# A change to a kernel

A Trainium2 kernel in raw Bass. Each change is traced through the code before it is run; then its result is given, and at the end why.

## The inputs

From the reference program:

~~~python
kernel_name = 'mk_adaln_d1_jaxref_r4_e0b12a'
_drawn_inputs = setup_inputs
def setup_inputs(seed: int=0):
    np.random.seed(seed)
    _w = jnp.asarray
    def _L0_attn_setup():
        import jax, jax.numpy as jnp
        import numpy as np
        key = jax.random.key(seed)
        k1, k2, k3 = jax.random.split(key, 3)
        N, S, D = (8, 512, 256)
        x = jax.random.normal(k1, (N, S, D), dtype=jnp.float32)
        std = np.sqrt(2.0 / D).astype(np.float32)
        w_lhs = jax.random.normal(k2, (1, 1, D), dtype=jnp.float32) * std
        w_rhs = jax.random.normal(k3, (1, 1, D), dtype=jnp.float32) * std
        return {'x': x, 'w_lhs': w_lhs, 'w_rhs': w_rhs}
    _L0_attn_in = _L0_attn_setup()
    def _L0_ffn_setup():
        import jax, jax.numpy as jnp
        import numpy as np
        HIDDEN = 256
        INTER = 1024
        key = jax.random.key(seed)
        k1, k2, k3, k4, k5 = jax.random.split(key, 5)
        hidden_states = jax.random.normal(k1, (4, 512, HIDDEN), dtype=jnp.float32)
        W1 = jax.random.normal(k2, (HIDDEN, INTER), dtype=jnp.float32) * (1.0 / np.sqrt(HIDDEN))
        b1 = jax.random.normal(k3, (INTER,), dtype=jnp.float32) * 0.02
        W2 = jax.random.normal(k4, (INTER, HIDDEN), dtype=jnp.float32) * (1.0 / np.sqrt(INTER))
        b2 = jax.random.normal(k5, (HIDDEN,), dtype=jnp.float32) * 0.02
        return {'hidden_states': hidden_states, 'W1': W1, 'b1': b1, 'W2': W2, 'b2': b2}
    _L0_ffn_in = _L0_ffn_setup()
    _L0_c = _w((lambda *s: np.random.randn(*s).astype(np.float32) * 0.05)(8, 256))
    _L0_wmod = _w((lambda *s: np.random.randn(*s).astype(np.float32) * 0.05)(256, 6 * 256) * 256 ** (-0.5))
    _d = {'L0_attn_x': _L0_attn_in['x'], 'L0_attn_w_lhs': _L0_attn_in['w_lhs'], 'L0_attn_w_rhs': _L0_attn_in['w_rhs'], 'L0_ffn_W1': _L0_ffn_in['W1'], 'L0_ffn_b1': _L0_ffn_in['b1'], 'L0_ffn_W2': _L0_ffn_in['W2'], 'L0_ffn_b2': _L0_ffn_in['b2'], 'L0_c': _L0_c, 'L0_wmod': _L0_wmod}
    _x0 = _d['L0_attn_x']
    _d['L0_attn_x'] = jax.random.normal(jax.random.fold_in(jax.random.key(seed), 1), (8, 1024, 256), dtype=_x0.dtype)
    del _x0
    return _d
def setup_inputs(seed=0):
    import zlib
    import numpy as np
    out = dict(_drawn_inputs(seed))
    spreads = {}
    factors = {'L0_attn_w_lhs': 8.0, 'L0_attn_w_rhs': 8.0, 'L0_ffn_b1': 8.0, 'L0_ffn_b2': 8.0}
    for name, (base, spread) in spreads.items():
        noise = np.random.default_rng([zlib.crc32(name.encode()), seed]).standard_normal(out[name].shape)
        drawn = base * np.exp(spread * noise) if base else spread * noise
        out[name] = jnp.asarray(drawn.astype(out[name].dtype))
    for name, factor in factors.items():
        out[name] = (out[name] * factor).astype(out[name].dtype)
    return out
~~~

## The kernel

This version passes the check below. Parts that the changes do not touch are left out, as marked.

~~~python
from contextlib import ExitStack
import concourse.bass as bass
from concourse import mybir
F32 = mybir.dt.float32
F32R = mybir.dt.float32r
ALU = mybir.AluOpType
ACT = mybir.ActivationFunctionType
AX = mybir.AxisListType
P = 128
EPS = 1e-5
BEFORE_STEPS = {
    "pe": """
        MA.0+ T0.0+ MF.1+ MF.0+ SA.0+ T0.1+
    """,
    "act": """
        MA.0+ T0.0+ T0.1+
    """,
    "dve": """
        L1.0+ SI.0+ N0.0+ L1.1+ T0.0+ N0.1+ T0.1+
    """,
    "pool": """
        L1.0+ N0.0+ L1.1+ N0.1+
    """,
    "sp": """
    """,
}
FIRST_STEPS = {
    "pe": """
        MF.2 MF.3 SC.0 SC.1 MD.0 SC.2 SC.3 SC.4 SC.5 MB.0 SC.6 SC.7 AU.0 AU.1 AV.0 WR.0 AV.1 MB.1 AV.2 AV.3 AV.4
        AV.5 AV.6 AV.7 TP.0
    """,
    "act": """
        WS.0 N1.0+ EU.0 EU.1 EU.2 EX.0 MC.0 EU.3 L1.0+ EX.1 EX.2 TH.0+ EX.3 N1.1+ EX.4 EX.5 RL.0+ EX.6 N2.0
        EX.7 TH.1+ RL.1+ T2.0
    """,
    "dve": """
        MF.0 WQ.0 SC.0 SC.1 L1.0+ SC.2 GA.0 SC.3 BH.0+ SC.4 SC.5 SU.0 SU.1 SC.6 SC.7 SU.2 SB.0 SB.1 SU.3 SB.2
        L1.1+ AV.0 SB.3 SB.4 AV.1 AV.2 BH.1+ SB.5 AV.3 TH.0+ SB.6 AV.4 SB.7 XG.0 AV.5 AV.6 TH.1+ AV.7 XG.1
        T2.0 VO.0
    """,
    "pool": """
        L1.0+ WS.0 XC.0 WQ.0 L1.1+ XC.1 XC.2 XC.3 L2.0 L2.1
    """,
    "sp": """
        GB.0 SH.0+ AM.0 XT.1+ RH.0+ SH.1+ RH.1+ X0.0+
    """,
}
SECOND_STEPS = {
    "pe": """
        SC.0 SC.1 F.0- SC.2 F.1- SC.3 F.2- SC.4 SC.5 G.0- F.3- F.4- SC.6 F.5- G.1- G.2- SC.7 F.6- G.3- F.7-
        G.4- G.5- G.6- G.7- F.8- F.9- F.10- G.8- F.11- AV.0 AV.1 F.12- F.13- G.9- AV.2 G.10- G.11- F.14- AV.3
        F.15- AV.4 AV.5 G.12- G.13- AV.6 AV.7 G.14- G.15-
    """,
    "act": """
        N2.1- VN.0 F.0- F.1- V.0 F.2- VN.1 F.3- T2.1- F.4- N1.0+ F.5- F.6- V.1 F.7- L1.0+ MP.0 F.8- F.9- EX.0
        SM.0 EX.1 SM.1 F.10- EX.2 F.11- N1.1+ EX.3 SM.2 TH.0+ F.12- MP.1 SM.3 F.13- EX.4 SM.4 EX.5 SM.5 TH.1+
        N2.0 EX.6 SM.6 EX.7 SM.7 F.14- F.15- MC.0 RL.0+ RL.1+ T2.0
    """,
    "dve": """
        SC.0 XG.2- B2.1- SC.1 XG.3- VL.0 SC.2 SC.3 ST.0 V.0 QT.0 SC.4 ST.1 VL.1 L1.0+ SC.5 ST.2 ST.3 T2.1-
        SC.6 SC.7 QT.1 MX.0 V.1 BH.0+ VP.0+ OUT.0- SB.0 SB.1 L1.1+ SB.2 SM.0 SM.1 SB.3 MX.1 MX.2 AV.0 AV.1
        SM.2 BH.1+ AV.2 XG.0 SB.4 SB.5 SM.3 TH.0+ SM.4 AV.3 SB.6 SM.5 AV.4 SB.7 B2.0 AV.5 SM.6 TH.1+ SM.7 AV.6
        AV.7 XG.1 OUT.1- T2.0
    """,
    "pool": """
        F.0- F.1- F.2- F.3- L1.0+ XC.0 F.4- XC.1 F.5- F.6- F.7- F.8- XC.2 F.9- L1.1+ F.10- F.11- L2.0 F.12-
# ... lines 67 to 73 left out
STEPS = {
# ... lines 75 to 99 left out
LAST_STEPS = {
# ... lines 101 to 124 left out
AFTER_STEPS = {
# ... lines 126 to 142 left out
class Phase:
    def __init__(self, orders, which, turn_base):
        suffixes = {"-": "prev", "+": "next"}
        self.steps = {}
        for engine, order in orders.items():
            self.steps[engine] = []
            for step in order.split():
                if suffixes.get(step[-1], "this") in which:
                    kind, number = step.rstrip("+-").split(".")
                    self.steps[engine].append((kind, int(number)))
        self.has = which
        self.turn_base = turn_base
        self.turns = [step for step in self.steps["dve"] if step[0] in ("TH", "T2")]
    def turn(self, b, kind, n):
        return self.turn_base(b) + self.turns.index((kind, n))
def phases(NB):
    made = {}
    def add(name, which, turn_base, steps):
        made[name] = Phase(steps, which, turn_base)
        return len(made[name].turns)
# ... lines 163 to 170 left out
def block_kernel(nc, x, w_lhs, w_rhs, W1, b1, W2, b2, cT, wmod, out):
    NB, ROWS, D = x.shape
    FF = W1.shape[1]
    T = ROWS // P
    DK = D // P
    FT = FF // P
    HR = ROWS // 2
    HT = T // 2
    QP = 32
    Q = P // QP
    RING = 3
    VW = D + 2
    VP = D + 4
    assert T == 8 and DK == 2 and FT == 8 and HR == 512 and NB >= 4
    NF = 2 * FT
    first_col = [P * j for j in range(T)]
    first_col[3], first_col[7] = 2 * P, 6 * P
    QCOLS = [(0, 1, 2), (1, 2, 3), (2, 3), (0, 3)]
    UPPER, TURNS = 26, 6
    PACKED = [0, 3, 6, 8]
    MAX_ORDER = [3, 0, 1, 2]
    PH = phases(NB)
    x_rows = x.rearrange("b (h t p) d -> b h p t d", p=P, h=2)
    out_rows = out.rearrange("b (h t p) d -> b h p t d", p=P, h=2)
    mod_rows = nc.dram_tensor("mod_rows", [NB, 4, D], F32, kind="Internal").ap()
    score_blocks = nc.dram_tensor("score_blocks", [2, P, Q * 2 * P], F32, kind="Internal").ap()
    quarter_blocks = nc.dram_tensor("quarter_blocks", [2, P, Q * TURNS * QP], F32, kind="Internal").ap()
    max_rows = nc.dram_tensor("max_rows", [2, P, HT], F32, kind="Internal").ap()
    block_rows = nc.dram_tensor("block_rows", [P, D * HT], F32, kind="Internal").ap()
    with ExitStack() as ctx:
        sb = lambda name, shape, dt=F32: ctx.enter_context(nc.sbuf_tensor(name, shape, dt))
        psum = lambda name, shape: ctx.enter_context(nc.psum_tensor(name, shape, F32))
        sem = lambda name: ctx.enter_context(nc.semaphore(name))
        ident = sb("ident", [P, P])
        W1hi, W1lo = sb("W1hi", [P, DK, FF], F32R), sb("W1lo", [P, DK, FF], F32R)
        W2hi, W2lo = sb("W2hi", [P, FT, D], F32R), sb("W2lo", [P, FT, D], F32R)
# ... lines 207 to 210 left out
        attn_mod, gb_b2, gb_all = sb("attn_mod", [P, 2, D]), sb("gb_b2", [P, D]), sb("gb_all", [P, D])
        S = sb("S", [P, T, ROWS])
# ... lines 213 to 219 left out
        with nc.sbuf_tensor("W1_sb", [P, DK, FF], F32) as W1_sb, nc.sbuf_tensor("W2_sb", [P, FT, D], F32) as W2_sb:
            pass
        with nc.sbuf_tensor("stage", [P, 2, Q, HT, 2, QP], F32) as stage, \
                nc.sbuf_tensor("stage_lr", [P, T, P], F32) as stage_lr, nc.sbuf_tensor("soft", [P, RING, T, P], F32) as soft:
            stage_q = [q.rearrange("p a b -> p (a b)")[:, 0:Q * TURNS * QP] for q in (soft[:, RING - 1], stage_lr[:])]
        Phi, Plo = sb("Phi", [P, RING, T, P], F32R), sb("Plo", [P, RING, T, P], F32R)
        with nc.sbuf_tensor("L_first", [P, DK, ROWS], F32) as L_first, nc.sbuf_tensor("R_first", [P, DK, ROWS], F32) as R_first:
# ... lines 227 to 229 left out
        with nc.sbuf_tensor("V_unsplit", [P, T, 2 * VP], F32) as V_unsplit:
            V_first = V_unsplit[:, :, VP:VP + VW]
        V = sb("V", [P, T, 2 * VP], F32R)
        sb("behind_V", [P, 96])
        x_cur = sb("x_cur", [P, T, D])
        x_mlp = sb("x_mlp", [P, T, D])
        ln_v, ln_t = sb("ln_v", [P, HT, D]), sb("ln_t", [P, HT, D])
# ... lines 237 to 245 left out
        mv2, nm2, rs2 = sb("mv2", [P, T, 2]), sb("nm2", [P, T]), sb("rs2", [P, T])
# ... lines 247 to 265 left out
        col = [psum("col0", [P, HR]), psum("col1", [P, HR])]
# ... lines 267 to 282 left out
        scale_mod_in, shift_mod_in, gb_b2_in, gb_in = sem("scale_mod_in"), sem("shift_mod_in"), sem("gb_b2_in"), sem("gb_in")
# ... lines 284 to 287 left out
        modT_mm, mod_mm, mod_step = sem("modT_mm"), sem("mod_mm"), sem("mod_step")
# ... lines 289 to 301 left out
        blocks_done, blocks_stored, turned, feat_mod = sem("blocks_done"), sem("blocks_stored"), sem("turned"), sem("feat_mod")
# ... lines 303 to 305 left out
        xc_done, xg_done = sem("xc_done"), sem("xg_done")
        ln1_stats, ln1_mv, ln1_eps, ln1_rstd, ln1_done = sem("ln1_stats"), sem("ln1_mv"), sem("ln1_eps"), sem("ln1_rstd"), sem("ln1_done")
        ln1_power, ln2_power = sem("ln1_power"), sem("ln2_power")
        ln2_eps, ln2_rstd, ln2_done = sem("ln2_eps"), sem("ln2_rstd"), sem("ln2_done")
# ... lines 310 to 317 left out
        def wait(eng, semaphore, value):
            if not (isinstance(value, int) and value <= 0):
                eng.wait_ge(semaphore, value)
        def wait_apart(eng, semaphore, value):
            eng.wait_ge(semaphore, value)
            eng.sem_inc(passed, 1)
        def over_batches(eng, part):
            part(-1, PH["before"])
            part(0, PH["first"])
            part(1, PH["second"])
            with eng.Fori(2, NB - 1) as b:
                part(b, PH["middle"])
            part(NB - 1, PH["last"])
            part(NB, PH["after"])
        block = ctx.enter_context(nc.Block())
        @block.sync
        def _(sp):
# ... lines 335 to 351 left out
            def store_blocks(turn):
                sp.wait_ge(blocks_done, turn + 1)
                sp.dma_start(block_rows, blocks[:]).then_inc(blocks_stored, 16)
            def load_turned(turn, without_dma):
                sp.wait_ge(blocks_stored, 16 * (turn - without_dma) + 16)
                for q in range(Q):
                    cols = slice(q * DK * P, (q + 1) * DK * P)
                    sp.dma_start(blocks[q * QP:(q + 1) * QP, :].rearrange("a (i f) -> a i f", i=Q),
                                 block_rows[:, cols].rearrange("(i a) f -> a i f", a=QP)).then_inc(turned, 16)
            def part(b, ph):
                f = b - 1
                for kind, n in ph.steps["sp"]:
# ... lines 364 to 410 left out
                    elif kind == "XT":
                        if n == 1 and ph is not PH["first"]:
                            sp.wait_ge(v_ln, HT * (2 * b + 1))
                        else:
                            sp.wait_ge(blocks_done, ph.turn(b, "TH", 0) + 1 if n == 1 else ph.turn(b, "T2", 1) + 1)
                        sp.dma_start(ln_t[:], x_rows[b + 1, n]).then_inc(ln1_in, 16)
                    elif kind == "X1":
                        sp.wait_ge(xg_done, T // 2 * b)
                        sp.dma_start(x_cur[:, HT:T, :], x_rows[b, 1]).then_inc(x_in[1], 16)
                    elif kind == "X0":
                        sp.wait_ge(xg_done, T // 2 * b + 2)
                        if ph is PH["first"]:
                            sp.wait_ge(ln2_done, 1)
                        sp.dma_start(x_cur[:, 0:HT, :], x_rows[b + 1, 0]).then_inc(x_in[0], 16)
                    elif kind == "O0":
                        sp.wait_ge(out_done, 4 * f + 2)
                        sp.dma_start(out_rows[f, 0], x_mlp[:, 0:HT, :]).then_inc(stored[0], 16)
                    elif kind == "OT":
                        sp.wait_ge(tile_out if n < HT - 1 else last_out, n + 1 if n < HT - 1 else 1)
                        sp.dma_start(out_rows[f, 1][:, n, :], x_mlp[:, HT + n, :]).then_inc(stored[1], 16)
                    elif kind == "O1":
                        if ph is PH["after"]:
# ... lines 433 to 435 left out
                        sp.dma_start(out_rows[f, 1][:, 2 * n:2 * n + 2, :],
                                     x_mlp[:, HT + 2 * n:HT + 2 * n + 2, :]).then_inc(stored[1], 16)
            part(0, PH["first"])
            part(1, PH["second"])
# ... lines 440 to 446 left out
        def _(pe):
            def wmod_part(kk, m, start, width):
                staged, at = (wmod_a, m * D) if m < 2 else (wmod_b, (m - 2) * D)
                return staged[:, kk, at + start:at + start + width]
            def keep_busy(count):
                for _ in range(count):
                    nc.tensor.matmul(score[0][:, 0:P], ident[:], ident[:], start=True, stop=True)
            def modulation_by_feature(part, modT):
                for k in range(DK):
                    for kk in range(DK):
                        last = nc.tensor.matmul(modT[:, k * NB:(k + 1) * NB], wmod_part(kk, part, k * P, P), siluT[:, kk, :],
                                                start=(kk == 0), stop=(kk == DK - 1))
                return last
            def part(b, ph):
                f = b - 1
                def second_layer(i):
# ... lines 463 to 465 left out
                    if i == 0:
                        pe.wait_ge(xg_done, T // 2 * f + T // 2)
                    elif it == 0 and apart:
                        pe.wait_ge(av_read, T * NB)
# ... lines 470 to 484 left out
                for kind, n in ph.steps["pe"]:
# ... lines 486 to 542 left out
                        if it == 0:
                            pe.wait_ge(feat_done, DK * (ph.turn_base(b) + half))
                        pe.wait_ge(col_read, NF * f + n + 1)
                        tile, cols = slice(it * P, (it + 1) * P), slice(half * HR, (half + 1) * HR)
                        for kk in range(DK):
                            nc.tensor.matmul(col[n % 2][:], W1hi[:, kk, tile], h2hi[:, kk, cols], start=(kk == 0), stop=False)
                            nc.tensor.matmul(col[n % 2][:], W1hi[:, kk, tile], h2lo[:, kk, cols], start=False, stop=False)
                            last = nc.tensor.matmul(col[n % 2][:], W1lo[:, kk, tile], h2hi[:, kk, cols], start=False, stop=(kk == DK - 1))
                        last.then_inc(col_done, 1)
                    elif kind == "G":
                        second_layer(n)
                    elif kind == "GT":
                        pe.wait_ge(hid_lo_done, NF * f + NF - 1)
                        pe.wait_ge(hid_hi_done, NF * f + NF)
                        for t in range(HT):
                            o, cols = last_acc[t], slice(t * P, (t + 1) * P)
                            for i in (NF - 2, NF - 1):
                                slot, it = i % RING, i % FT
                                nc.tensor.matmul(o, hid_hi[:, slot, cols], W2hi[:, it, :], start=False, stop=False, skip_group_check=True)
                                nc.tensor.matmul(o, hid_hi[:, slot, cols], W2lo[:, it, :], start=False, stop=False, skip_group_check=True)
                                if i == NF - 1 and t == 0:
                                    pe.wait_ge(last_lo_done, 1)
                                last = nc.tensor.matmul(o, hid_lo[:, slot, cols], W2hi[:, it, :], start=False, stop=(it == FT - 1), skip_group_check=True)
                            last.then_inc(tile_done, 1)
                    elif kind == "MA":
                        pe.wait_ge(pool_const, 2)
                        keep_busy(16)
                        pe.wait_ge(silu_step, 1)
                        pe.wait_ge(wmod_a_in, 16)
                        for at, m in enumerate((1, 0)):
                            last = modulation_by_feature(m, mod_a_ps[:, at * DK * NB:(at + 1) * DK * NB])
                            if at == 0:
                                keep_busy(1)
                        last.then_inc(modT_mm, 1)
                        keep_busy(1)
                    elif kind == "T0":
                        pe.wait_ge(v_first[n], HT)
                        if n == 1:
                            pe.wait_ge(modT_ready, 2)
                        for kk in range(DK):
                            for t in range(HT):
                                last = nc.tensor.transpose(featT_ps[n][kk][:, t * P:(t + 1) * P], V_first[:, n * HT + t, kk * P:(kk + 1) * P], ident[:])
                            last.then_inc(featT_done, 1)
                        if n == 0:
                            keep_busy(3)
                    elif kind == "SA":
                        pe.wait_ge(l_ready, DK)
                        pe.wait_ge(r_ready, DK)
                        for kk in range(DK):
                            nc.tensor.matmul(score[0][:, 0:HR], L_first[:, kk, 0:P], R_first[:, kk, 0:HR], start=(kk == 0), stop=(kk == DK - 1))
                    elif kind == "MF":
# ... lines 594 to 597 left out
                        if n == 3:
                            last.then_inc(modT_mm, 1)
                    elif kind == "MD":
                        pe.wait_ge(row_cols_ready, 1)
                        nc.tensor.transpose(by_batch_ps, row_cols, ident[:]).then_inc(mod_mm, 1)
                    elif kind == "WR":
                        pe.wait_ge(w_ready, 2)
# ... lines 605 to 610 left out
                    elif kind == "TP":
                        pe.wait_ge(ln2_done, 1)
                        for kk in range(DK):
                            for t in range(HT):
                                last = nc.tensor.transpose(first_turn[kk][:, t * P:(t + 1) * P], ln_t[:, t, kk * P:(kk + 1) * P], ident[:])
                            last.then_inc(featT_done if kk == 0 else blocks_done, 1)
                    elif kind == "AU":
                        if n == 0:
# ... lines 619 to 640 left out
                            nc.tensor.matmul(o, Phi[:, slot, t, :], V[:, t, 0:VW], start=(t == 0), stop=False)
                            nc.tensor.matmul(o[:, 0:D], Phi[:, slot, t, :], V[:, t, VP:VP + D], start=False, stop=False)
                        pe.wait_ge(plo_done, T * (b - 1) + n + 1)
                        for t in range(T):
                            last = nc.tensor.matmul(o, Plo[:, slot, t, :], V[:, t, VP:VP + VW], start=False, stop=(t == T - 1))
                        last.then_inc(av_done, 1)
            over_batches(pe, part)
        @block.scalar
        def _(act):
            act.wait_ge(c_in, 16)
            nc.scalar.activation(sig, cT_sb, ACT.Exp, scale=-1.0).then_inc(sig_step, 1)
            act.sem_inc(col_read, 2)
            def part(b, ph):
                f = b - 1
                for kind, n in ph.steps["act"]:
                    if kind == "F":
                        act.wait_ge(col_done, NF * f + n + 1)
                        if n >= 2:
                            act.wait_ge(hid_lo_done, NF * f + n - 1)
                        nc.scalar.activation(hid[:, n % 2, :], col[n % 2][:], ACT.Relu, bias=b1T[:, n % FT:n % FT + 1]).then_inc(col_read, 1)
                        act.wait_ge(col_read, NF * f + n + 3)
                        if n >= RING:
                            act.wait_ge(acc_done, NF * f + n - RING + 1)
                        nc.scalar.activation(hid_hi[:, n % RING, :], hid[:, n % 2, :], ACT.Copy).then_inc(hid_hi_done, 1)
                    elif kind in ("TH", "T2"):
                        mod = mod_a if kind == "TH" else mod_b
                        if kind == "TH":
                            act.wait_ge(mod_a_ready, b + 1)
                        else:
                            act.wait_ge(mod_b_ready, (b if n == 0 else f) + 1)
                        turn, cols = ph.turn(b, kind, n), slice(n * HR, (n + 1) * HR)
                        by_tensor = ph is PH["first"] and kind == "T2"
                        if not by_tensor:
                            act.wait_ge(turned, 16 * Q * (turn if ph is PH["first"] else turn - 1) + 16 * Q)
                        for kk in range(DK):
                            wait(act, feat_done, DK * turn + kk - 1)
                            rows, feature = featT[:, kk, :].rearrange("p (t i r) -> p t i r", t=HT, r=QP), by_feature[:, kk]
                            if by_tensor:
                                rows, feature = featT[:, kk, :], first_turn[kk]
                                act.wait_ge(featT_done if kk == 0 else blocks_done, 2 * DK + 1 if kk == 0 else turn + 1)
                            nc.scalar.activation(rows, feature, ACT.Identity, scale=mod[:, kk:kk + 1],
                                                 bias=mod[:, DK + kk:DK + kk + 1]).then_inc(feat_mod, 1)
                            act.wait_ge(feat_mod, DK * turn + kk + 1)
                            if kind == "TH":
                                if n == 0 and kk == 0:
                                    act.wait_ge(scores_done, T * b + T)
                                if ph is PH["first"] and n == 0 and kk == 0:
                                    act.wait_ge(roots_ready, 2)
                                nc.scalar.activation(Lhi[:, kk, cols], featT[:, kk, :], ACT.Copy, scale=root[:, kk:kk + 1])
                                nc.scalar.activation(Rhi[:, kk, cols], featT[:, kk, :], ACT.Copy, scale=root_r[:, kk:kk + 1]).then_inc(feat_hi, 1)
                            else:
                                nc.scalar.activation(h2hi[:, kk, cols], featT[:, kk, :], ACT.Copy).then_inc(feat_hi, 1)
                    elif kind == "MP":
                        act.wait_ge(scores_read, T * b + HT * (n + 1))
                        act.wait_ge(max_loaded, 16 * (2 * b + n - 1))
                        nc.scalar.activation(max_ps[:, n * HR:(n + 1) * HR].rearrange("p (a r) -> p a r", a=HT), max_in[n].rearrange("p (r a) -> p a r", a=HT), ACT.Copy).then_inc(max_done, 1)
                    elif kind == "RL":
                        cols = slice(n * HR, (n + 1) * HR)
                        for kk in range(DK):
                            act.wait_ge(feat_done, DK * ph.turn(b, "TH", n) + kk + 1)
                            nc.scalar.activation(Rlo[:, kk, cols], Llo[:, kk, cols].bitcast(F32), ACT.Copy, scale=sign_r[:, kk:kk + 1]).then_inc(right_lo, 1)
                    elif kind == "WS":
                        act.wait_ge(bias_in, 32)
                        act.wait_ge(w_in, 32)
                        nc.scalar.activation(W1hi[:], W1_sb[:], ACT.Copy).then_inc(w_hi_ready, 1)
                        nc.scalar.activation(W2hi[:], W2_sb[:], ACT.Copy).then_inc(w_hi_ready, 1)
                    elif kind == "L1" and n == 0:
                        nc.scalar.activation(mod_a[:], mod_cols[:, b + 1, 0:2 * DK], ACT.Copy).then_inc(mod_a_ready, 1)
                    elif kind == "MA":
                        act.wait_ge(modT_mm, 1)
                        modT = mod_a_ps.rearrange("p (n b) -> p b n", b=NB)
                        nc.scalar.activation(mod_cols[:, :, 0:DK], modT[:, :, 0:DK], ACT.Identity, bias=1.0).then_inc(modT_ready, 1)
# ... lines 713 to 731 left out
                    elif kind == "VN":
# ... lines 733 to 735 left out
                        for t in range(HT):
                            i = n * HT + t
                            nc.scalar.activation(ln_v[:, t, :], x_cur[:, i, :], ACT.Identity, scale=rs1[:, i:i + 1], bias=nb1[:, i:i + 1]).then_inc(v_mean, 1)
                    elif kind == "V":
                        act.wait_ge(v_ln, HT * (2 * b + n - 1))
# ... lines 741 to 767 left out
                    elif kind == "N2":
                        batch = b if n == 0 else f
                        if n == 1:
                            act.wait_ge(blocks_done, ph.turn_base(b))
                        elif "next" in ph.has:
                            act.wait_ge(blocks_done, ph.turn(b, "TH", 1) + 1)
                        else:
                            act.wait_ge(blocks_done, ph.turn(b, "T2", 1) + 1)
                        act.wait_ge(ln2_rstd, 2 * batch + n + 1)
                        for t in range(HT):
                            i = n * HT + t
                            last = nc.scalar.activation(ln_t[:, t, :], x_cur[:, i, :], ACT.Identity, scale=rs2[:, i:i + 1], bias=nb2[:, i:i + 1])
                        last.then_inc(ln2_done, 1)
            over_batches(act, part)
        @block.vector
        def _(dve):
            V_ = nc.vector
# ... lines 785 to 789 left out
            def silu():
                dve.wait_ge(sig_step, 1)
                V_.tensor_scalar(sig1, sig, 1.0, None, ALU.add).then_inc(sig_step, 1)
                dve.wait_ge(sig_step, 2)
                V_.reciprocal(sig2, sig1).then_inc(sig_step, 1)
                dve.wait_ge(sig_step, 3)
                V_.tensor_tensor(siluT, cT_sb, sig2, ALU.mult).then_inc(silu_step, 1)
            def modulation_by_feature(first, modT):
                modT = modT.rearrange("p (n b) -> p b n", b=NB)
                for n in range(2):
                    V_.tensor_scalar(mod_cols[:, :, (first + n) * DK:(first + n + 1) * DK], modT[:, :, n * DK:(n + 1) * DK],
                                     1.0 - n, None, ALU.add).then_inc(modT_ready, 1)
            def gates():
                g = mod_b_ps[:, 2 * DK * NB:4 * DK * NB].rearrange("p (m k b) -> p m k b", m=2, k=DK)
# ... lines 804 to 811 left out
                ga, gb = mags[:, 0, :, :], out[:, 2, :, :]
                V_.scalar_tensor_tensor(ga, signs[:, 0, :, :], -1.0, ga, ALU.add, ALU.mult).then_inc(mod_step, 1)
                V_.scalar_tensor_tensor(gb, signs[:, 1, :, :], -1.0, mags[:, 1, :, :], ALU.add, ALU.mult).then_inc(mod_step, 1)
                dve.wait_ge(mod_step, 6)
                mod = mod_cols[:].rearrange("p b (n k) -> p n k b", k=DK)
                V_.tensor_tensor(out[:, 0, :, :], mod[:, 0, :, :], ga, ALU.mult)
                V_.tensor_tensor(out[:, 1, :, :], mod[:, 1, :, :], ga, ALU.mult)
                V_.tensor_tensor(out[:, 3, :, :], gb, b2T[:].unsqueeze(2).broadcast_to([P, DK, NB]), ALU.mult).then_inc(row_cols_ready, 1)
            def part(b, ph):
                f = b - 1
                for kind, n in ph.steps["dve"]:
                    if kind == "SC":
                        if ph is PH["first"] and n == 7:
                            dve.wait_ge(modT_mm, 1)
                        dve.wait_ge(scores_done, T * b + n + 1)
                        if ph is PH["first"]:
# ... lines 828 to 844 left out
                    elif kind == "SU":
                        if n == 0:
                            dve.wait_ge(max_done, 1)
                        tile, most = S[:, 0:HT, n * P:(n + 1) * P], first_max[0][:, n * P:(n + 1) * P].unsqueeze(1)
                        V_.tensor_tensor(tile, tile, most.broadcast_to([P, HT, P]), ALU.subtract).then_inc(sub_upper, 1)
                    elif kind == "SB" and ph is PH["first"]:
                        if n == 0:
# ... lines 852 to 855 left out
                        tile, most = S[:, rows, n * P:(n + 1) * P], first_max[n // HT][:, n % HT * P:(n % HT + 1) * P].unsqueeze(1)
                        V_.tensor_tensor(tile, tile, most.broadcast_to(list(tile.shape)), ALU.subtract).then_inc(sub_done, 1)
                    elif kind == "SB":
                        tile, h, t = soft[:, n % RING, :, :], n // HT, n % HT
# ... lines 860 to 875 left out
                        if h == 0:
                            dve.wait_ge(scores_turned[n // 2], 16 * Q * b)
                            V_.tensor_tensor(by_quarter(tile[:, HT:T]), lower[:, n // 2, :, :, n % 2, :].rearrange("p u v r -> p v u r"),
                                             by_quarter(most.broadcast_to([P, HT, P])), ALU.subtract).then_inc(sub_done, 1)
                        else:
                            V_.tensor_tensor(tile[:, 0:HT], s_upper[:, :, t, :], most.broadcast_to([P, HT, P]), ALU.subtract).then_inc(sub_done, 1)
                    elif kind == "ST":
                        dve.wait_ge(scores_read, T * b + n + 1)
# ... lines 884 to 912 left out
                    elif kind == "AV":
# ... lines 914 to 923 left out
                        if ph is PH["first"]:
                            V_.tensor_tensor(x_cur[:, n, :], product, x_cur[:, n, :], ALU.add).then_inc(av_read, 1)
                        else:
                            V_.scalar_tensor_tensor(x_cur[:, n, :], product, inv_sum[:], x_cur[:, n, :], ALU.mult, ALU.add).then_inc(av_read, 1)
                        dve.wait_ge(av_read, e)
                        V_.bn_stats(stats[:, n % HT, :], x_cur[:, n, :]).then_inc(x2_stats, 1)
                        wait_apart(dve, x2_stats, e)
                        V_.bn_aggr(mv2[:, n, :], stats[:, n % HT, :]).then_inc(x2_mv, 1)
                    elif kind == "MF":
                        dve.wait_ge(modT_mm, 2)
                        dve.wait_ge(bias_in, 32)
                        modulation_by_feature(2, mod_b_ps)
# ... lines 936 to 954 left out
                    elif kind == "N0":
                        dve.wait_ge(ln1_rstd, n + 1)
                        for i in range(n * HT, n * HT + 2):
                            V_.tensor_scalar(V_first[:, i, 0:D], x_cur[:, i, :], nm1[:, i:i + 1], rs1[:, i:i + 1], ALU.add, ALU.mult).then_inc(v_first[n], 1)
                    elif kind == "T0":
                        cols = slice(n * HR, (n + 1) * HR)
                        if n == 0:
                            dve.wait_ge(modT_ready, 2)
                            dve.wait_ge(scale_in, 32)
                            V_.tensor_tensor(mod_r[:].rearrange("p (n k) -> p n k", k=DK), mod_cols[:, 0, 0:2 * DK].rearrange("p (n k) -> p n k", k=DK),
                                             wr[:].unsqueeze(1).broadcast_to([P, 2, DK]), ALU.mult).then_inc(mod_r_ready, 1)
                            dve.wait_ge(mod_r_ready, 1)
                        for kk in (1, 0):
# ... lines 968 to 970 left out
                            V_.tensor_scalar(R_first[:, kk, cols], featT_ps[n][kk], mod_r[:, kk:kk + 1], mod_r[:, DK + kk:DK + kk + 1],
                                             ALU.mult, ALU.add).then_inc(r_ready, 1)
                    elif kind == "V":
                        tiles = slice(n * HT, (n + 1) * HT)
                        dve.wait_ge(v_hi, 2 * b + n - 1)
                        V_.tensor_tensor(V[:, tiles, 0:D], ln_v[:], V[:, tiles, VP:VP + D].bitcast(F32), ALU.subtract).then_inc(v_done, 1)
                    elif kind in ("BH", "B2"):
# ... lines 978 to 980 left out
                        else:
                            turn = ph.turn(b, "T2", n)
                            dve.wait_ge(ln2_done, 2 * (b if n == 0 else f) + n + 1)
                        wait(dve, feat_mod, DK * turn)
                        chunks = ln_t[:].rearrange("p t (k q r) -> p k t q r", k=DK, r=QP)
                        V_.transpose(by_chunk[:, 0], chunks[:, 0])
                        V_.transpose(by_chunk[:, 1], chunks[:, 1]).then_inc(blocks_done, 1)
                    elif kind in ("TH", "T2"):
                        turn, cols = ph.turn(b, kind, n), slice(n * HR, (n + 1) * HR)
                        for kk in range(DK):
                            dve.wait_ge(feat_hi, DK * turn + kk + 1)
                            if kind == "TH":
                                V_.scalar_tensor_tensor(Llo[:, kk, cols], featT[:, kk, :], root[:, kk:kk + 1],
# ... lines 994 to 1001 left out
                    elif kind == "OT":
# ... lines 1003 to 1005 left out
                        dve.wait_ge(tile_mul, HT)
                        V_.tensor_tensor(x_mlp[:, T - 1, :], ln_v[:, HT - 1, :], x_mlp[:, T - 1, :], ALU.add).then_inc(last_out, 1)
                    elif kind == "OUT":
                        if n == 0:
                            dve.wait_ge(gb_in, 16 * b)
                            dve.wait_ge(xg_done, T // 2 * b)
                        for a in range(2):
                            if a == 0:
# ... lines 1014 to 1019 left out
                            dve.wait_ge(acc_mul, 4 * f + 2 * n + a + 1)
                            V_.tensor_tensor(x_mlp[:, tiles, :], acc[:, a, :, :], x_mlp[:, tiles, :], ALU.add).then_inc(out_done, 1)
                    elif kind == "VL":
                        if n == 0:
                            dve.wait_ge(scale_mod_in, 16 * (b + 1))
                        dve.wait_ge(v_mean, HT * (b + n))
                        V_.tensor_tensor(ln_v[:], ln_v[:], attn_mod[:, 0:1, :].broadcast_to([P, HT, D]), ALU.mult).then_inc(v_ln, HT)
                    elif kind == "WQ":
                        dve.wait_ge(scale_in, 32)
                        for m, w in enumerate((wl, wr)):
                            V_.tensor_scalar(w_sign[:, m, :], w[:], 0.0, 2.0, ALU.is_ge, ALU.mult).then_inc(w_step, 1)
                            V_.tensor_scalar(w_abs[:, m, :], w[:], -1.0, None, ALU.mult).then_inc(w_step, 1)
                        dve.wait_ge(w_step, 4)
                        for m, w in enumerate((wl, wr)):
                            V_.tensor_tensor(w_abs[:, m, :], w_abs[:, m, :], w[:], ALU.max).then_inc(w_abs_ready, 1)
                        V_.tensor_scalar(w_sign[:, 0, :], w_sign[:, 0, :], -1.0, None, ALU.add).then_inc(w_step, 1)
                        dve.wait_ge(w_step, 5)
                        V_.scalar_tensor_tensor(sign_r[:], w_sign[:, 1, :], -1.0, w_sign[:, 0, :], ALU.add, ALU.mult).then_inc(w_abs_ready, 1)
                    elif kind == "VP":
                        dve.wait_ge(ln1_done, 2 * b + 1)
                        dve.wait_ge(v_done, 2 * b)
                        dve.wait_ge(scale_mod_in, 16 * (b + 2))
                        V_.tensor_tensor(ln_v[:], ln_t[:], attn_mod[:, 0:1, :].broadcast_to([P, HT, D]), ALU.mult).then_inc(v_ln, HT)
                    elif kind == "VO":
                        for half in range(2):
                            V_.memset(V[:, :, half * VP + D:half * VP + D + 1].bitcast(F32), 1.0)
                            V_.memset(V[:, :, half * VP + D + 1:half * VP + VW].bitcast(F32), 0.0)
                    elif kind == "XG":
                        batch = b if n < 2 else f
                        if n in (0, 2):
                            wait(dve, stored[n // 2], 16 * batch if n == 0 else 32 * batch + 16)
                            dve.wait_ge(gb_b2_in, 16 * (batch + 1))
                        V_.tensor_tensor(x_mlp[:, 2 * n:2 * n + 2, :], x_cur[:, 2 * n:2 * n + 2, :],
                                        gb_b2[:].unsqueeze(1).broadcast_to([P, 2, D]), ALU.add).then_inc(xg_done, 1)
            over_batches(dve, part)
        @block.gpsimd
        def _(pool):
            G = nc.gpsimd
            G.memset(ident[:], 0.0).then_inc(pool_const, 1)
            pool.wait_ge(pool_const, 1)
            G.affine_select(out=ident[:], in_=ident[:], compare_op=ALU.not_equal, fill=1.0, base=0,
                            pattern=[[-1, P]], channel_multiplier=1).then_inc(pool_const, 1)
            pool.wait_ge(const_ready, 1)
            def statistics(mv, nm, rs, nb, h, eps_done, power_done, rstd_done, count):
                tiles = slice(h * HT, (h + 1) * HT)
                G.tensor_scalar(nm[:, tiles], mv[:, tiles, 0], -1.0, 0.0, ALU.mult, ALU.add)
                G.tensor_scalar(var_eps[:], mv[:, tiles, 1], 1.0, EPS, ALU.mult, ALU.add).then_inc(eps_done, 1)
                pool.wait_ge(eps_done, count)
                G.tensor_tensor(rs[:, tiles], var_eps[:], half_power[:], ALU.pow).then_inc(power_done, 1)
                pool.wait_ge(power_done, count)
                G.tensor_tensor(nb[:, tiles], nm[:, tiles], rs[:, tiles], ALU.mult).then_inc(rstd_done, 1)
            def part(b, ph):
                f = b - 1
                for kind, n in ph.steps["pool"]:
                    if kind == "F":
                        pool.wait_ge(hid_hi_done, NF * f + n + 1)
                        G.tensor_tensor(hid_lo[:, n % RING, :], hid[:, n % 2, :], hid_hi[:, n % RING, :].bitcast(F32),
                                        ALU.subtract).then_inc(hid_lo_done, 1)
                    elif kind == "OT":
                        for t in range(HT - 1):
                            pool.wait_ge(tile_mul, t + 1)
                            G.tensor_tensor(x_mlp[:, HT + t, :], ln_v[:, t, :], x_mlp[:, HT + t, :], ALU.add).then_inc(tile_out, 1)
                    elif kind == "L1":
                        if "prev" in ph.has:
                            wait_apart(pool, v_ln, HT * (2 * b + n - 1))
                        wait_apart(pool, ln1_mv, HT * (2 * b + 3 + n))
                        statistics(mv1, nm1, rs1, nb1, n, ln1_eps, ln1_power, ln1_rstd, 2 * b + 3 + n)
                    elif kind == "L2":
                        wait_apart(pool, x2_mv, T * b + HT * (n + 1))
                        statistics(mv2, nm2, rs2, nb2, n, ln2_eps, ln2_power, ln2_rstd, 2 * b + n + 1)
                    elif kind == "N0":
                        pool.wait_ge(ln1_rstd, n + 1)
                        for i in range(n * HT + 2, (n + 1) * HT):
                            G.tensor_scalar(V_first[:, i, 0:D], x_cur[:, i, :], nm1[:, i:i + 1], rs1[:, i:i + 1], ALU.add, ALU.mult).then_inc(v_first[n], 1)
                    elif kind == "WQ":
                        pool.wait_ge(w_abs_ready, 3)
                        G.tensor_tensor(w_root[:], w_abs[:], root_power[:], ALU.pow).then_inc(w_power, 1)
                        pool.wait_ge(w_power, 1)
                        G.tensor_tensor(root[:], w_root[:, 0, :], w_root[:, 1, :], ALU.mult).then_inc(roots_ready, 1)
                        pool.wait_ge(roots_ready, 1)
                        G.tensor_tensor(root_r[:], root[:], sign_r[:], ALU.mult).then_inc(roots_ready, 1)
                    elif kind == "WS":
                        for i, (lo, hi, both) in enumerate(((W1lo, W1hi, W1_sb[:]), (W2lo, W2hi, W2_sb[:]))):
                            pool.wait_ge(w_hi_ready, i + 1)
                            chunk = lo.shape[1] // 2
                            for c in range(0, lo.shape[1], chunk):
                                for half in range(2):
                                    cols = slice(half * lo.shape[2] // 2, (half + 1) * lo.shape[2] // 2)
                                    last = G.tensor_tensor(lo[:, c:c + chunk, cols], both[:, c:c + chunk, cols], hi[:, c:c + chunk, cols].bitcast(F32), ALU.subtract)
                            last.then_inc(w_ready, 1)
                    elif kind == "XC":
                        if n == 0:
                            pool.wait_ge(shift_mod_in, 16 * (b + 1))
                        pair = x_cur[:, 2 * n:2 * n + 2, :]
                        if ph is PH["first"]:
                            pool.wait_ge(v_first[n // 2], HT)
                        else:
                            if n == 0 and ph is not PH["second"]:
                                pool.wait_ge(x_in[0], 16 * (b + 1))
                            pool.wait_ge(v_ln, HT * (2 * b + n // 2 - 1))
                        G.tensor_tensor(pair, pair, attn_mod[:, 1:2, :].broadcast_to([P, 2, D]), ALU.add).then_inc(xc_done, 1)
            over_batches(pool, part)
def kernel(L0_attn_x, L0_attn_w_lhs, L0_attn_w_rhs, L0_ffn_W1, L0_ffn_b1, L0_ffn_W2, L0_ffn_b2, L0_c, L0_wmod):
    import numpy as np
    import concourse.bacc as bacc
    from concourse.bass_utils import run_bass_kernel_spmd
    def by_feature(v):
        return np.ascontiguousarray(np.asarray(v).reshape(-1, P).T)
    arrays = {
        "x": np.ascontiguousarray(L0_attn_x),
        "w_lhs": by_feature(L0_attn_w_lhs),
        "w_rhs": by_feature(L0_attn_w_rhs),
        "W1": np.ascontiguousarray(L0_ffn_W1),
        "b1": by_feature(L0_ffn_b1),
        "W2": np.ascontiguousarray(L0_ffn_W2),
        "b2": by_feature(L0_ffn_b2),
        "cT": np.ascontiguousarray(np.asarray(L0_c).T),
        "wmod": np.ascontiguousarray(L0_wmod),
    }
    nc = bacc.Bacc("TRN2", target_bir_lowering=False, num_devices=1)
    args = [nc.dram_tensor(name, a.shape, mybir.dt.from_np(a.dtype), kind="ExternalInput").ap() for name, a in arrays.items()]
    out = nc.dram_tensor("out", arrays["x"].shape, F32, kind="ExternalOutput").ap()
    block_kernel(nc, *args, out)
    result = run_bass_kernel_spmd(nc, [arrays], core_ids=[0])
    return result.results[0]["out"]
~~~

## The check

Each version is built for the chip and then run in the instruction-level simulator with its race detector on. The run must end, and the outputs must be finite and agree with the reference within bounds. A version can fail by a data race, a semaphore race, a deadlock, NaN or inf, wrong values, a read of memory that it has not written, or a refusal by the build. The simulator fills memory that was never written with NaN and refuses most reads of bytes that still belong to an earlier tile. The race detector takes semaphore waits and drains, with what follows from them, as order. Queue order serves between TensorE's matmuls and transposes, except in the row-tile case below; on another engine it does not order a compute instruction's write after an earlier compute instruction's read, whatever the distance. It also counts as data races, when nothing orders them, two engines on one PSUM bank and 32-partition quadrant, reads included; two matmuls from different row tiles of one tiling mode into one bank and quadrant; and two Pool instructions in which different Q7 cores both read or both write the same 16 partitions, the cores being counted from each operand's start partition. A wait on an engine's compute instruction covers its earlier compute instructions. Most reads of SBUF or PSUM bytes last written under another tensor's name are refused, padding included.

## Change 1, to the kernel above

~~~diff
--- before.py
+++ after.py
@@ -30,16 +30,16 @@
         AV.5 AV.6 AV.7 TP.0
     """,
     "act": """
-        WS.0 N1.0+ EU.0 EU.1 EU.2 EX.0 MC.0 EU.3 L1.0+ EX.1 EX.2 TH.0+ EX.3 N1.1+ EX.4 EX.5 RL.0+ EX.6 N2.0
-        EX.7 TH.1+ RL.1+ T2.0
+        WS.0 N1.0+ EU.0 EU.1 EU.2 EX.0 MC.0 EU.3 L1.0+ EX.1 EX.2 TH.0+ EX.3 N1.1+ EX.4 EX.5 RL.0+ EX.6 TK.0+
+        EX.7 TK.1+ RL.1+ T2.0
     """,
     "dve": """
         MF.0 WQ.0 SC.0 SC.1 L1.0+ SC.2 GA.0 SC.3 BH.0+ SC.4 SC.5 SU.0 SU.1 SC.6 SC.7 SU.2 SB.0 SB.1 SU.3 SB.2
-        L1.1+ AV.0 SB.3 SB.4 AV.1 AV.2 BH.1+ SB.5 AV.3 TH.0+ SB.6 AV.4 SB.7 XG.0 AV.5 AV.6 TH.1+ AV.7 XG.1
+        L1.1+ AV.0 SB.3 SB.4 AV.1 AV.2 BH.1+ SB.5 AV.3 TH.0+ SB.6 AV.4 SB.7 AV.5 TH.1+ AV.6 AV.7 XG.1
         T2.0 VO.0
     """,
     "pool": """
-        L1.0+ WS.0 XC.0 WQ.0 L1.1+ XC.1 XC.2 XC.3 L2.0 L2.1
+        L1.0+ WS.0 XC.0 WQ.0 L1.1+ XC.1 XC.2 XC.3 L2.0 N2.0 XG.0 L2.1
     """,
     "sp": """
         GB.0 SH.0+ AM.0 XT.1+ RH.0+ SH.1+ RH.1+ X0.0+
@@ -564,6 +564,11 @@
                                     pe.wait_ge(last_lo_done, 1)
                                 last = nc.tensor.matmul(o, hid_lo[:, slot, cols], W2hi[:, it, :], start=False, stop=(it == FT - 1), skip_group_check=True)
                             last.then_inc(tile_done, 1)
+                        mv, still = W2hi[:].rearrange("p i d -> p (i d)"), W1hi[:].rearrange("p k n -> p (k n)")
+                        for c in (4, 8, 16, 32, 64):
+                            moving = mv[:, 96:96 + 2 * D].rearrange("p (n m c) -> p n m c", m=2, c=c)[:, :, 0, :]
+                            for _ in range(6):
+                                nc.tensor.matmul(col[0][:, 0:D].rearrange("p (n c) -> p n c", c=c), still[:, 96:96 + P], moving, start=True, stop=True)
                     elif kind == "MA":
                         pe.wait_ge(pool_const, 2)
                         keep_busy(16)
@@ -662,7 +667,10 @@
                         if n >= RING:
                             act.wait_ge(acc_done, NF * f + n - RING + 1)
                         nc.scalar.activation(hid_hi[:, n % RING, :], hid[:, n % 2, :], ACT.Copy).then_inc(hid_hi_done, 1)
-                    elif kind in ("TH", "T2"):
+                    elif kind in ("TH", "T2", "TK"):
+                        chunks = (n,) if kind == "TK" else range(DK)
+                        if kind == "TK":
+                            kind, n = "TH", 1
                         mod = mod_a if kind == "TH" else mod_b
                         if kind == "TH":
                             act.wait_ge(mod_a_ready, b + 1)
@@ -672,7 +680,7 @@
                         by_tensor = ph is PH["first"] and kind == "T2"
                         if not by_tensor:
                             act.wait_ge(turned, 16 * Q * (turn if ph is PH["first"] else turn - 1) + 16 * Q)
-                        for kk in range(DK):
+                        for kk in chunks:
                             wait(act, feat_done, DK * turn + kk - 1)
                             rows, feature = featT[:, kk, :].rearrange("p (t i r) -> p t i r", t=HT, r=QP), by_feature[:, kk]
                             if by_tensor:
@@ -1049,6 +1057,9 @@
                         if n in (0, 2):
                             wait(dve, stored[n // 2], 16 * batch if n == 0 else 32 * batch + 16)
                             dve.wait_ge(gb_b2_in, 16 * (batch + 1))
+                        if n == 1 and ph is PH["first"]:
+                            dve.wait_ge(gb_b2_in, 16)
+                            dve.wait_ge(xg_done, 1)
                         V_.tensor_tensor(x_mlp[:, 2 * n:2 * n + 2, :], x_cur[:, 2 * n:2 * n + 2, :],
                                         gb_b2[:].unsqueeze(1).broadcast_to([P, 2, D]), ALU.add).then_inc(xg_done, 1)
             over_batches(dve, part)
@@ -1118,6 +1129,16 @@
                                 pool.wait_ge(x_in[0], 16 * (b + 1))
                             pool.wait_ge(v_ln, HT * (2 * b + n // 2 - 1))
                         G.tensor_tensor(pair, pair, attn_mod[:, 1:2, :].broadcast_to([P, 2, D]), ALU.add).then_inc(xc_done, 1)
+                    elif kind == "N2":
+                        pool.wait_ge(ln2_rstd, 1)
+                        pool.wait_ge(blocks_done, ph.turn(b, "TH", 1) + 1)
+                        for t in range(HT):
+                            last = G.tensor_scalar(ln_t[:, t, :], x_cur[:, t, :], nm2[:, t:t + 1], rs2[:, t:t + 1], ALU.add, ALU.mult)
+                        last.then_inc(ln2_done, 1)
+                    elif kind == "XG":
+                        pool.wait_ge(modT_mm, 2)
+                        pool.wait_ge(gb_b2_in, 16)
+                        G.tensor_tensor(x_mlp[:, 0:2, :], x_cur[:, 0:2, :], gb_b2[:].unsqueeze(1).broadcast_to([P, 2, D]), ALU.add).then_inc(xg_done, 1)
             over_batches(pool, part)
 def kernel(L0_attn_x, L0_attn_w_lhs, L0_attn_w_rhs, L0_ffn_W1, L0_ffn_b1, L0_ffn_W2, L0_ffn_b2, L0_c, L0_wmod):
     import numpy as np
~~~

### Trace

1. The hunks in order.
 - `FIRST_STEPS["act"]`: `N2.0` goes, `TH.1+` becomes `TK.0+` before `EX.7` and `TK.1+` after it.
 - `FIRST_STEPS["dve"]`: `XG.0` goes, and `TH.1+` moves from after `AV.6` to after `AV.5`.
 - `FIRST_STEPS["pool"]`: `N2.0 XG.0` come between `L2.0` and `L2.1`.
 - PE `GT`: 30 matmuls from `W2hi` and `W1hi` into `col[0]`.
 - ACT: the `TK` kind does one `kk` of `TH.1`.
 - DVE `XG.1` of the first phase gains waits on `gb_b2_in` and `xg_done`.
 - Pool: `N2` writes `ln_t` and increments `ln2_done`; `XG` writes `x_mlp[:, 0:2]` and increments `xg_done`.

2. Turn numbering. `self.turns` takes TH and T2 from the DVE list, which still reads TH.0, TH.1, T2.0. `TK` is never looked up, because `kind, n = "TH", 1` comes before `ph.turn(b, kind, n)`. Parsing "TK.0+" gives a "next" step, as "TH.1+" did. Turn indices are unchanged.

3. `TK` values. Let t be the turn of TH.1. TK.0 waits for `mod_a_ready` 1, `turned` 16*4*t+64 and `feat_done` 2t-1. It then increments `feat_mod` to 2t+1, waits for it, and increments `feat_hi` to 2t+1. TK.1 repeats the first two waits, waits for `feat_done` 2t, and takes `feat_mod` and `feat_hi` to 2t+2. These are the numbers of the old loop. The branches for `n == 0` do not apply to either half. TH.0 and T2 get `range(DK)`. RL.1 still comes after both halves. The split changes only what ACT does between the halves.

4. Can DVE TH.1 before AV.6 close a cycle? DVE waits there for `feat_hi` 2t+2, which needs TK.1, which needs EX.7. EX.7 needs SB.7, which is ahead of AV.5 on DVE. PE's AV.4 is read by DVE's AV.4, also ahead. The EX body and part of DVE's AV are left out; the printed lines ask for nothing from AV.6 or AV.7. `turned` needs BH.1, which is ahead of AV.3, and the sp reload. EX.7 does not need PE's AV.6. No cycle shows in the printed lines.

5. Pool order. L2.0 waits for `x2_mv` 4, which is DVE's AV.3. N2 waits for `ln2_rstd` 1 and for `blocks_done` t+1. BH.1 gives the latter and stands on DVE before AV.3. XG waits for `modT_mm` 2 (MA gives 1, MF.3 gives 2) and for `gb_b2_in` 16, the load of sp's first step. L2.1 then waits for `x2_mv` 8, which is AV.7. DVE waits for `xg_done` 1 only after AV.7, and Pool's XG needs neither AV.7 nor L2.1. PE's TP waits for `ln2_done` 1 after its AV.7, and Pool supplies it independently. This chain drains.

6. Is Pool's `ln_t` write ordered with earlier users? The tile held batch 1's second half: XT.1's DMA, the L1.1 statistics, ACT's N1.1, and DVE's BH.1 transposes. `V_.transpose(by_chunk[:, 1], chunks[:, 1]).then_inc(blocks_done, 1)` is the last reader, it waited for the normalisation, and Pool waits for its increment. A wait on an engine's compute instruction covers its earlier compute instructions, so the L1.1 reads are covered too. That closes WAR and WAW.

7. N2's operands. `x_cur[:, 0:4]` was last written by AV.0 to AV.3, under `x2_mv` 4. `nm2` and `rs2` come from Pool's own `statistics`, and `ln2_rstd` is incremented by the instruction after both, so the wait covers them. The trap of the Trainium skill's GPSIMD page, that consecutive Pool instructions are no barrier between Q7 cores, does not bite: each operand starts at partition 0 and a wait stands between. (x - mean) * rs equals the old scale-and-bias form. All operands are in SBUF, and N0 uses the same `tensor_scalar` form.

8. Later reuse of what N2 read. Second-phase L2.0 on Pool rewrites `nm2[:, 0:4]` and `rs2`; queue order alone does not serve there. It waits for `x2_mv` 12, given by DVE's AV.3 of batch 1, which needs PE's AV, which follows TP's wait for `ln2_done` 1. N2's reads are thus ordered first. `var_eps` is untouched by N2.

9. `ln2_done` now has two incrementers, Pool once and then ACT. Can ACT's N2.1 come first? ACT's T2.0, earlier on its queue, waits for `blocks_done` turn+1, given by TP's last transpose, which waited for Pool's `ln2_done`. ACT's increment therefore follows Pool's, and value 1 can only be Pool's. DVE's B2.1 waits for 2. The `ln_t` rewrite in N2.1 is behind TP's reads by `act.wait_ge(blocks_done, ph.turn_base(b))`.

10. `xg_done`: Pool's XG gives 1, and DVE's XG.1 waits for `xg_done` 1 before adding the second. The two increments are in order. sp's X0 waits for 2 and for `ln2_done` 1 before overwriting `x_cur[:, 0:4]`. That covers Pool's N2 and XG reads, DVE's XG.1 reads and DVE's earlier `bn_stats`. DVE's later OUT accesses to `x_mlp` follow its own wait. XG.1 lost the `gb_b2_in` wait that stood in XG.0 and gets `dve.wait_ge(gb_b2_in, 16)`. The `stored` wait was for value 0, so nothing was lost there.

11. Did DVE queue history protect `x_mlp[:, 0:2]` for XG? Lines 237 to 245 are left out, and another name may share these bytes. The wait for `modT_mm` 2 covers PE's reads of the staged modulation weights. `x2_mv` 4 covers DVE up to AV.3, and `blocks_done` covers ACT's N1.1 and before. Between AV.3 and the old XG.0 place DVE ran only TH.0, SB.6, AV.4 and SB.7, whose printed operands are not `x_mlp`. Nothing printed leaves an unordered user.

12. GT matmul shapes. `mv` is 8*256 = 2048 wide and `still` 2*1024 = 2048. Columns 96 to 608 give 512 elements. For c = 4, n = 64; for c = 64, n = 4; index 0 of m leaves 256 moving elements each time. The output `col[0][:, 0:256]` splits into n by c likewise. Stationary is 128 columns. Both sides are F32R, written by ACT under these names, and the output is 1 KiB of one bank. Five values of c by six give 30 matmuls.

13. Is `col[0]`'s bank free? GT uses f with `pe.wait_ge(hid_hi_done, NF * f + NF)`, so ACT's F.15 copy is complete, and with it the F.14 Relu, the last reader of `col[0]`. `col0` is [P, 512] fp32, a full 2 KiB bank. `last_acc` was accumulating while F.10 to F.15 wrote both `col` banks, so it cannot lie there. `start=True` clears bits only in its own bank, as the Trainium skill's PSUM page has it for a zero region, so the finished accumulators keep theirs. Nobody reads `col[0]` afterwards. The increments to `tile_done` are attached before, so DVE's OT is not delayed. This addition is a timing load without effect on the output.

14. Weighing. No printed line yields a race, cycle or changed value. The riskiest new access is Pool's write of `ln_t` in N2, closed by `pool.wait_ge(blocks_done, ph.turn(b, "TH", 1) + 1)`; next is Pool's write of `x_mlp`, closed as far as printed by `pool.wait_ge(modT_mm, 2)`. Residual doubt sits in the left-out aliases and the EX body. The forecast is that the version passes.

Verdict before the run: it passes the check (chance of passing: 80 in 100).

### Result

The version passed the check. It also gave the right result on a Trainium2 chip.

## Why change 1 passed

A near version failed with a semaphore race:

~~~text
SemaphoreRace: DVE (I-4399) increments semaphore 172:xg_done from 2 to 3 and is not ordered after SP (I-88)'s wait for it >= 2, which can be met by Pool (I-5476) (incremented it to 1) and also by this update: on hardware the wait may pass after either.
~~~

From that version to this one:

~~~diff
--- before.py
+++ after.py
@@ -1058,4 +1058,7 @@
                             wait(dve, stored[n // 2], 16 * batch if n == 0 else 32 * batch + 16)
                             dve.wait_ge(gb_b2_in, 16 * (batch + 1))
+                        if n == 1 and ph is PH["first"]:
+                            dve.wait_ge(gb_b2_in, 16)
+                            dve.wait_ge(xg_done, 1)
                         V_.tensor_tensor(x_mlp[:, 2 * n:2 * n + 2, :], x_cur[:, 2 * n:2 * n + 2, :],
                                         gb_b2[:].unsqueeze(1).broadcast_to([P, 2, D]), ALU.add).then_inc(xg_done, 1)
~~~

The riskiest place is the semaphore `xg_done`, which now counts from two engines in the first phase: Pool's `XG` adds the first 1 and DVE's `XG.1` the second. The sp queue's `X0` waits for the total, `sp.wait_ge(xg_done, T // 2 * b + 2)`, which is 2 for batch 0, and then overwrites `x_cur[:, 0:HT, :]`.

The line that keeps it right is DVE's `dve.wait_ge(xg_done, 1)` before `XG.1`. It places Pool's increment first, so 2 can only mean that both are done.

The near version lacks that wait and the `gb_b2_in` wait. There nothing orders Pool's increment before DVE's. The message says that SP's wait for 2 can be met by Pool's increment, which made the count 1 in that run, and also by an update by DVE that took it from 2 to 3, so that the wait may pass after either. By the step lists that update is the second phase's `XG.2-`, DVE's next step on `xg_done` after `XG.1`: were both to land before Pool's, they alone would make 2, and SP could pass while Pool still reads `x_cur[:, 0:2, :]`.

With the wait in place DVE cannot reach any later increment before Pool's. The rule: an increment that a `wait_ge` did not count, and that can help to meet it in place of one that it counted, must be ordered after that wait or after the increments that the wait counted. `ln2_done` also has two incrementers, and ACT's second one comes after `T2.0`, which waits on `TP`, which waited for Pool's.

The trace in hindsight. Step 10 decided it: "DVE's XG.1 waits for `xg_done` 1 before adding the second". Step 9 does the same for `ln2_done`, and the code bears it out.

Step 4 rested on the left-out `EX` body and part of `AV`, step 11 on left-out buffer lines, and step 13 on the unseen place of `last_acc`, which it inferred. The passing run, and the right result on the chip, settle those doubts for this program.

Recounted: `TK` takes `feat_hi` to 2t+1 and 2t+2, `GT` adds 5 × 6 = 30 matmuls of 256 columns, and columns 96 to 608 lie within 2048.

To carry over. When a step that increments a counted semaphore moves to another engine, check that each increment that a wait for their sum does not count is ordered after that wait or after the increments that it counts, and that the step left behind still has the waits it inherited by queue order.
